# Start-up weight loads gathered onto the sync queue, and the order of the router-share and query/key matmuls in the pipeline's first steps

A Trainium2 kernel in raw Bass, reviewed for correctness before it was run.

## The reference

~~~python
import numpy as np
import jax
import jax.numpy as jnp
def _softmax(x, axis=-1):
    return jax.nn.softmax(x, axis=axis)
def _gelu(x):
    return jax.nn.gelu(x, approximate=True)
def _silu(x):
    return jax.nn.silu(x)
def _sigmoid(x):
    return jax.nn.sigmoid(x)
def _layernorm(x, axis=-1, eps=1e-05):
    m = jnp.mean(x, axis=axis, keepdims=True)
    v = jnp.var(x, axis=axis, keepdims=True)
    return (x - m) / jnp.sqrt(v + eps)
def _scatter_add(tgt, idx, src, axis=0):
    return tgt.at[idx].add(src)
def _segment_sum(src, seg, n):
    return jax.ops.segment_sum(src, seg, n)
kernel_name = 'mk_seq_preln_d1_jaxref_r8_98e748'
def setup_inputs(seed: int=0):
    np.random.seed(seed)
    _w = jnp.asarray
    def _L0_attn_setup():
        import jax, jax.numpy as jnp
        import numpy as np
        FEATS = 128
        HEAD = 16
        HEAD_DIM = FEATS // HEAD
        EPS = 1e-12
        def _l2norm(t):
            n = jnp.sqrt(jnp.sum(t * t, axis=-1, keepdims=True))
            return t / jnp.maximum(n, EPS)
        key = jax.random.key(seed)
        ks = jax.random.split(key, 10)
        s = 0.02
        inp = {'x': jax.random.normal(ks[0], (4, 256, FEATS), dtype=jnp.float32), 'Wq': jax.random.normal(ks[1], (FEATS, FEATS), dtype=jnp.float32) * s, 'bq': jnp.zeros((FEATS,), dtype=jnp.float32), 'Wk': jax.random.normal(ks[2], (FEATS, FEATS), dtype=jnp.float32) * s, 'bk': jnp.zeros((FEATS,), dtype=jnp.float32), 'Wv': jax.random.normal(ks[3], (FEATS, FEATS), dtype=jnp.float32) * s, 'bv': jnp.zeros((FEATS,), dtype=jnp.float32), 'Wo': jax.random.normal(ks[4], (FEATS, FEATS), dtype=jnp.float32) * s, 'bo': jnp.zeros((FEATS,), dtype=jnp.float32), 'm': jnp.full((HEAD,), 0.5, dtype=jnp.float32)}
        return inp
    _L0_attn_in = _L0_attn_setup()
    def _L0_ffn_setup():
        import jax, jax.numpy as jnp
        import numpy as np
        B, S, H, E, K = (4, 256, 128, 8, 2)
        F = 4 * H
        key = jax.random.key(seed)
        ks = jax.random.split(key, 6)
        s_h = 1.0 / np.sqrt(H)
        s_f = 1.0 / np.sqrt(F)
        return {'x': jax.random.normal(ks[0], (B, S, H), dtype=jnp.float32), 'Wg': jax.random.uniform(ks[1], (E, H), minval=-s_h, maxval=s_h, dtype=jnp.float32), 'w1': jax.random.uniform(ks[2], (E, H, F), minval=-s_h, maxval=s_h, dtype=jnp.float32), 'b1': jax.random.uniform(ks[3], (E, F), minval=-s_h, maxval=s_h, dtype=jnp.float32), 'w2': jax.random.uniform(ks[4], (E, F, H), minval=-s_f, maxval=s_f, dtype=jnp.float32), 'b2': jax.random.uniform(ks[5], (E, H), minval=-s_f, maxval=s_f, dtype=jnp.float32)}
    _L0_ffn_in = _L0_ffn_setup()
    _d = {'L0_attn_x': _L0_attn_in['x'], 'L0_attn_Wq': _L0_attn_in['Wq'], 'L0_attn_bq': _L0_attn_in['bq'], 'L0_attn_Wk': _L0_attn_in['Wk'], 'L0_attn_bk': _L0_attn_in['bk'], 'L0_attn_Wv': _L0_attn_in['Wv'], 'L0_attn_bv': _L0_attn_in['bv'], 'L0_attn_Wo': _L0_attn_in['Wo'], 'L0_attn_bo': _L0_attn_in['bo'], 'L0_attn_m': _L0_attn_in['m'], 'L0_ffn_Wg': _L0_ffn_in['Wg'], 'L0_ffn_w1': _L0_ffn_in['w1'], 'L0_ffn_b1': _L0_ffn_in['b1'], 'L0_ffn_w2': _L0_ffn_in['w2'], 'L0_ffn_b2': _L0_ffn_in['b2']}
    _x0 = _d['L0_attn_x']
    _d['L0_attn_x'] = jax.random.normal(jax.random.fold_in(jax.random.key(seed), 1), (16, 256, 128), dtype=_x0.dtype)
    del _x0
    return _d
def reference(L0_attn_x, L0_attn_Wq, L0_attn_bq, L0_attn_Wk, L0_attn_bk, L0_attn_Wv, L0_attn_bv, L0_attn_Wo, L0_attn_bo, L0_attn_m, L0_ffn_Wg, L0_ffn_w1, L0_ffn_b1, L0_ffn_w2, L0_ffn_b2):
    def _L0_attn_ref(x, Wq, bq, Wk, bk, Wv, bv, Wo, bo, m):
        import jax, jax.numpy as jnp
        import numpy as np
        FEATS = 128
        HEAD = 16
        HEAD_DIM = FEATS // HEAD
        EPS = 1e-12
        def _l2norm(t):
            n = jnp.sqrt(jnp.sum(t * t, axis=-1, keepdims=True))
            return t / jnp.maximum(n, EPS)
        b, n, f = x.shape
        def proj(W, bias):
            y = x @ W + bias
            return y.reshape(b, n, HEAD, HEAD_DIM).transpose(0, 2, 1, 3)
        q = _l2norm(proj(Wq, bq))
        k = _l2norm(proj(Wk, bk))
        v = proj(Wv, bv)
        sim = jnp.einsum('bhid,bhjd->bhij', q, k)
        sigma_m = jax.nn.sigmoid(m).reshape(1, HEAD, 1, 1)
        scaling = jnp.asarray(n, dtype=x.dtype) ** sigma_m
        attn = sim / scaling
        out = jnp.einsum('bhij,bhjd->bhid', attn, v)
        out = out.transpose(0, 2, 1, 3).reshape(b, n, f)
        return out @ Wo + bo
    def _L0_ffn_ref(x, Wg, w1, b1, w2, b2):
        import jax, jax.numpy as jnp
        import numpy as np
        B, S, H, E, K = (4, 256, 128, 8, 2)
        F = 4 * H
        logits = jnp.einsum('bsh,eh->bse', jax.lax.stop_gradient(x), Wg)
        probs = jax.nn.softmax(logits, axis=-1)
        topk_w, topk_idx = jax.lax.top_k(probs, K)
        h = jnp.einsum('bsh,ehf->bsef', x, w1) + b1
        h = jax.nn.gelu(h, approximate=False)
        eo = jnp.einsum('bsef,efh->bseh', h, w2) + b2
        sel = jnp.take_along_axis(eo, topk_idx[..., None], axis=2)
        out = jnp.sum(topk_w[..., None] * sel, axis=2)
        return out
    x = L0_attn_x
    x = x + _L0_attn_ref(_layernorm(x, axis=-1), L0_attn_Wq, L0_attn_bq, L0_attn_Wk, L0_attn_bk, L0_attn_Wv, L0_attn_bv, L0_attn_Wo, L0_attn_bo, L0_attn_m)
    x = x + _L0_ffn_ref(_layernorm(x, axis=-1), L0_ffn_Wg, L0_ffn_w1, L0_ffn_b1, L0_ffn_w2, L0_ffn_b2)
    return x
_drawn_inputs = setup_inputs
def setup_inputs(seed=0):
    import zlib
    import numpy as np
    out = dict(_drawn_inputs(seed))
    spreads = {'L0_attn_bq': (0.0, 0.597),
     'L0_attn_bk': (0.0, 0.298),
     'L0_attn_bv': (0.0, 0.297),
     'L0_attn_bo': (0.0, 0.1),
     'L0_attn_m': (0.5, 0.6)}
    factors = {'L0_attn_Wk': 3.393, 'L0_attn_Wv': 3.557, 'L0_ffn_b1': 8.0, 'L0_ffn_b2': 6.768}
    for name, (base, spread) in spreads.items():
        noise = np.random.default_rng([zlib.crc32(name.encode()), seed]).standard_normal(out[name].shape)
        drawn = base * np.exp(spread * noise) if base else spread * noise
        out[name] = jnp.asarray(drawn.astype(out[name].dtype))
    for name, factor in factors.items():
        out[name] = (out[name] * factor).astype(out[name].dtype)
    return out
~~~

## The kernel before

This version passed the check below.

Parts that the change does not touch are left out, as marked.

~~~python
from contextlib import ExitStack
import numpy as np
import concourse.bass as bass
from concourse import mybir
P = 128
F32 = mybir.dt.float32
F32R = mybir.dt.float32r
BF16 = mybir.dt.bfloat16
I32 = mybir.dt.int32
ALU = mybir.AluOpType
ACT = mybir.ActivationFunctionType
AX = mybir.AxisListType.X
LN_EPS = 1e-5
L2_EPS = 1e-12
def moe_block(nc, x, Wq, bq, Wk, bk, Wv, bv, Wo, bo, m, Wg, w1, b1, w2, b2, out, xs, ys):
    NB, S, D = x.shape
    HEADS = m.shape[0]
    HD = D // HEADS
    E, _, F = w1.shape
    FC = F // P
    K = 2
    T = NB * S
    NT = T // P
    G = 4
    NG = NT // G
    BG = G * P // S
    TB = S // P
    REGION = T + P
    ROW = D + 1
    NS = K * NT + E - 1
    ESH = (E - 1).bit_length()
    U = 8
    NR = (NS + 1) // U
    SENT_OUT = K * T
    assert D == P and (NS + 1) % U == 0 and NG % 2 == 0 and NG >= 4 and E == NG
    x_v = x.rearrange("b (u p) f -> p (b u) f", p=P)
    out_v = out.rearrange("b (u p) f -> p (b u) f", p=P)
    ys_v = ys.rearrange("(k t p) f -> p k t f", k=K, p=P)
    with ExitStack() as ctx:
        def sb(name, shape, dt=F32):
            return ctx.enter_context(nc.sbuf_tensor(name, shape, dt))
        def pb(name, shape, dt=F32):
            return ctx.enter_context(nc.psum_tensor(name, shape, dt))
        def sem(name):
            return ctx.enter_context(nc.semaphore(name))
# ... lines 46 to 53 left out
        b2bc = sb("b2bc", [P, E, D])
        bobc = sb("bobc", [P, D])
        bocol = sb("bocol", [P, 1])
        wqk = sb("wqk", [P, 2 * D])
        wv = sb("wv", [P, D])
        wog = sb("wog", [P, D + E])
        wgrow = sb("wgrow", [E, D])
        wgT = sb("wgT", [P, E])
        bog = sb("bog", [P, G, E])
        brow = sb("brow", [1, 3 * D])
        ring = sb("ring", [P, E * F])
        b1row = ring[0:1, :].rearrange("p (e f) -> p e f", e=E)
        mcol = sb("mcol", [P, 1])
        ident = sb("ident", [P, P])
# ... lines 68 to 149 left out
        R = 4
# ... lines 151 to 167 left out
        s_xin = [sem(f"s_xin{i}") for i in range(3)]
        s_wa = sem("s_wa")
        s_wb = sem("s_wb")
        s_w2 = sem("s_w2")
        s_b2 = sem("s_b2")
# ... lines 173 to 175 left out
        s_cf = sem("s_cf")
        s_ea = sem("s_ea")
        s_eb = sem("s_eb")
        s_hm = sem("s_hm")
        s_pw = sem("s_pw")
        s_w = sem("s_w")
        s_ws = sem("s_ws")
        s_bo = sem("s_bo")
        s_w2h = sem("s_w2h")
        s_w2l = sem("s_w2l")
# ... lines 186 to 192 left out
        s_psX = sem("s_psX")
        s_xnT = sem("s_xnT")
        s_psQK = sem("s_psQK")
        s_sq = sem("s_sq")
# ... lines 197 to 232 left out
        s_pos = sem("s_pos")
        s_sp = sem("s_sp")
        s_slot = sem("s_slot")
        s_carry = sem("s_carry")
        s_scat = [sem(f"s_scat{i}") for i in range(2)]
        s_cnt = sem("s_cnt")
        s_tb = sem("s_tb")
        s_ptab = sem("s_ptab")
        s_tab = sem("s_tab")
        s_pad = sem("s_pad")
        s_pad2 = sem("s_pad2")
        s_dt = sem("s_dt")
        s_dlog = sem("s_dlog")
        s_elog = sem("s_elog")
        s_gt = sem("s_gt")
        s_gate = sem("s_gate")
        s_xt = [sem(f"s_xt{i}") for i in range(U)]
        s_psXT = sem("s_psXT")
        s_xTh = sem("s_xTh")
        s_xTl = sem("s_xTl")
        s_psH = sem("s_psH")
        s_h = sem("s_h")
        s_psHT = sem("s_psHT")
        s_hTh = sem("s_hTh")
        s_hTl = sem("s_hTl")
        s_psY = sem("s_psY")
        s_yl = sem("s_yl")
        s_y = sem("s_y")
        s_back = [sem(f"s_back{i}") for i in range(U)]
        s_yb = [sem(f"s_yb{i}") for i in range(R)]
        s_o0 = sem("s_o0")
        s_o1 = sem("s_o1")
        s_o = sem("s_o")
        s_out = sem("s_out")
        block = ctx.enter_context(nc.Block())
        def after(eng, s, v):
            if not isinstance(v, int) or v > 0:
                eng.wait_ge(s, v)
        def run_groups(eng, step):
            step(0, None, None, None, None, 0)
            step(1, 0, None, None, None, 1)
            step(2, 1, 0, None, None, 0)
            step(3, 2, 1, 0, None, 1)
            with eng.Fori(2, NG // 2) as i:
                for p in range(2):
                    n = i * 2 + p
                    step(n, n - 1, n - 2, n - 3, n - 4, p)
            step(None, NG - 1, NG - 2, NG - 3, NG - 4, 0)
            step(None, None, NG - 1, NG - 2, NG - 3, 1)
            step(None, None, None, NG - 1, NG - 2, 0)
            step(None, None, None, None, NG - 1, 1)
        def run_slots(one, eng, packed=False):
            def round(s0, i):
                e = []
                if packed:
                    v = eng.value_load(epack[0:1, bass.ds(i, 1)], min_val=0, max_val=E ** U - 1)
                    e = [(v >> (ESH * j)) & (E - 1) for j in range(U)]
                for b in range(U):
                    if not (isinstance(s0, int) and s0 + b >= NS):
                        one(s0 + b, b, i, e)
            round(0, 0)
            with eng.Fori(1, NR - 1) as i:
                round(i * U, i)
            round((NR - 1) * U, NR - 1)
        def norm_range(gn, gd):
            n = gn + 1 if gn is not None else gd + 5
            return 0 if gn is not None else G, 2 * G if gd is not None else G, n
        def prepared(gn):
            first, banks = {1: (0, [psX, psQ, psO[:, 0:512]]), 2: (3, [psX, psQ, psKV]), 3: (6, [psX, psQ])}[gn]
            return [(first + k, bank) for k, bank in enumerate(banks)]
        def pads(eng, experts, s):
            eng.wait_ge(s_ptab, 1)
            at = [eng.value_load(ptab[0:1, e:e + 1], min_val=0, max_val=E * REGION - P) for e in experts]
            for r in at:
                eng.dma_start(xs[bass.ds(r, P), :], padrow[:]).then_inc(s, 16)
        def tiles_of(t, g):
            return t[:, bass.ds(g * G, G)]
        @block.sync
        def _(sp):
            def vector(v):
                return v.rearrange("(a f) -> a f", a=1)
            sp.dma_start(xin[:, 0:G, :], x_v[:, 0:G, :]).then_inc(s_xin[0], 16)
            sp.dma_start(wgrow[:], Wg).then_inc(s_ea, 16)
            sp.dma_start(wqk[:, 0:D], Wq).then_inc(s_wa, 16)
            sp.dma_start(wqk[:, D:2 * D], Wk).then_inc(s_wa, 16)
            sp.dma_start(brow[0:1, 0:D], vector(bq)).then_inc(s_ea, 16)
            sp.dma_start(brow[0:1, D:2 * D], vector(bk)).then_inc(s_ea, 16)
            sp.dma_start(brow[0:1, 2 * D:3 * D], vector(bv)).then_inc(s_ea, 16)
            sp.dma_start(xin[:, G:2 * G, :], x_v[:, G:2 * G, :]).then_inc(s_xin[1], 16)
            sp.wait_ge(s_ea, 16 * 5)
            sp.wait_ge(s_wa, 16 * 3)
            sp.wait_ge(s_bo, 16 * 2)
            sp.dma_start(w1s[:], w1.rearrange("e d f -> d e f")).then_inc(s_wb, 16)
            sp.dma_start(xin[:, 2 * G:NT, :], x_v[:, 2 * G:NT, :]).then_inc(s_xin[2], 16)
            sp.dma_start(w2s[:].rearrange("p e (c d) -> p e c d", c=FC),
                         w2.rearrange("e (c p) d -> p e c d", p=P)).then_inc(s_w2, 16)
            sp.dma_start(b2bc[:], b2.partition_broadcast(P)).then_inc(s_b2, 16)
            sp.wait_ge(s_zero, 2)
            sp.dma_start(xs[E * REGION:E * REGION + P, :], padrow[:]).then_inc(s_pad, 16)
            sp.sem_inc(s_free, 2)
            with sp.Fori(0, NG // 2 - 1) as i:
                for p in range(2):
                    sp.wait_ge(s_scat[p], (i + 1) * (16 * G * K))
                    sp.sem_inc(s_free, 1)
            pads(sp, range(E // 2), s_pad)
            sp.wait_ge(s_tab, 1)
            sp.wait_ge(s_pad, 16 * (E // 2 + 1))
            sp.wait_ge(s_pad2, 16 * (E - E // 2))
            sp.wait_ge(s_w1r, E)
            for p in range(2):
                sp.wait_ge(s_scat[p], NG // 2 * 16 * G * K)
            def load(s, b, i, e):
                after(sp, s_back[b], 16 * i)
                r = sp.value_load(rtab[0:1, bass.ds(s, 1)], min_val=0, max_val=E * REGION)
                sp.dma_start(xt[:, b, :], xs[bass.ds(r, P), :]).then_inc(s_xt[b], 16)
            run_slots(load, sp)
            for b in range(U):
                sp.wait_ge(s_back[b], 16 * ((NS - 1 - b) // U + 1))
            for c in range(NG):
                if c >= R:
                    sp.wait_ge(s_o, c - R + 1)
                for k in range(K):
                    sp.dma_start(yback[:, c % R, k], ys_v[:, k, c * G:(c + 1) * G, :]).then_inc(s_yb[c % R], 16)
            sp.wait_ge(s_out, 16 * NG)
        @block.gpsimd
        def _(pool):
            pool.memset(ident[:], 0.0)
            pool.memset(negmean[:], -1.0 / D)
            pool.memset(onerow[:], 1.0 / D)
            pool.memset(eps[:], LN_EPS)
            pool.memset(headmask[:], 1.0)
            pool.memset(tri[:], 1.0)
            pool.memset(padrow[:], 0.0)
            pool.memset(ones[:], 1.0)
            pool.memset(onee[:], 1.0)
            pool.memset(scratch[:], 0.0)
            pool.memset(etabf[:], 0.0)
            for j in range(U):
                pool.memset(powers[0:1, j:j + 1], float(E ** j))
            pool.memset(seen[:], 0.0).then_inc(s_zero, 1)
            pool.wait_ge(s_zero, 1)
            pool.affine_select(out=ident[:], in_=ident[:], compare_op=ALU.not_equal, fill=1.0, base=0,
                               pattern=[[-1, P]], channel_multiplier=1)
            pool.affine_select(out=tri[:], in_=tri[:], compare_op=ALU.is_ge, fill=0.0, base=-1,
                               pattern=[[1, P]], channel_multiplier=-1)
            hm = headmask[:].rearrange("p (h d) -> p h d", h=HEADS)
            pool.affine_select(out=hm, in_=hm, compare_op=ALU.is_ge, fill=0.0, base=0,
                               pattern=[[-HD, HEADS], [0, HD]], channel_multiplier=1).then_inc(s_const, 1)
            pool.wait_ge(s_const, 1)
            pool.affine_select(out=hm, in_=hm, compare_op=ALU.is_ge, fill=0.0, base=HD - 1,
                               pattern=[[HD, HEADS], [0, HD]], channel_multiplier=-1).then_inc(s_const, 1)
            pool.iota(padrow[:, D:ROW].bitcast(I32), pattern=[[0, 1]], base=SENT_OUT,
                      channel_multiplier=0).then_inc(s_zero, 1)
            pool.iota(enumi[:], pattern=[[0, G], [0, K], [1, E]], base=0, channel_multiplier=0)
            pool.iota(regbasei[:], pattern=[[0, G], [REGION, E]], base=0, channel_multiplier=0)
            pool.iota(dest[:], pattern=[[P, NT], [T, K]], base=0, channel_multiplier=1)
            pool.iota(sidxi[:], pattern=[[1, NS]], base=0, channel_multiplier=0).then_inc(s_iota, 1)
            pool.wait_ge(s_bo, 32)
            for c in range(3):
                pool.wait_ge(s_xin[c], 16)
                n = G if c < 2 else NT - 2 * G
                t0 = c * G
                for q in range(t0, t0 + n, G):
                    pool.tensor_tensor(x2[:, q:q + G, :], xin[:, q:q + G, :],
                                       bobc[:].unsqueeze(1).to_broadcast([P, G, D]), ALU.add).then_inc(s_xb, 1)
            for e in range(E):
                pool.wait_ge(s_w1, e + 1)
                pool.tensor_tensor(w1s[0:1, e, :], w1s[0:1, e, :], b1row[0:1, e, :], ALU.add).then_inc(s_w1r, 1)
            for e in range(E):
                pool.wait_ge(s_w2h, e + 1)
                pool.tensor_tensor(w2p[:, e, :, 1, :], w2s[:, e, :].rearrange("p (c d) -> p c d", c=FC),
                                   w2p[:, e, :, 0, :].bitcast(F32), ALU.subtract).then_inc(s_w2l, 1)
            xs_bound = pool.to_reg(E * REGION - 1)
            ys_bound = pool.to_reg(K * T - 1)
            def carry_wait(n):
                after(pool, s_carry, n)
                pool.tensor_tensor(scratch[0:1, 1:2], scratch[0:1, 0:1], scratch[0:1, 0:1], ALU.add).then_inc(s_carry, 1)
            def step(gn, ga, gb, gc, gd, p):
                if gd is not None:
                    pool.wait_ge(s_slot, gd + 1)
                    pool.wait_ge(s_row, gd + 1)
                    carry_wait(gd)
                    for j in range(G):
                        for k in range(K):
                            pool.indirect_dma_start(
                                out=xs, out_offset=bass.IndirectOffsetOnAxis(ap=slot[:, p, j, k:k + 1], axis=0),
                                in_=row[:, p, j, k, :], in_offset=None,
                                bounds_check=xs_bound, oob_is_err=False).then_inc(s_scat[p], 16)
            run_groups(pool, step)
            def put(s, b, i, e):
                pool.wait_ge(s_y, s + 1)
                carry_wait(s + NG)
                pool.indirect_dma_start(
                    out=ys, out_offset=bass.IndirectOffsetOnAxis(ap=xt[:, b, D:ROW].bitcast(I32), axis=0),
                    in_=y[:, b, :], in_offset=None,
                    bounds_check=ys_bound, oob_is_err=False).then_inc(s_back[b], 16)
            run_slots(put, pool)
        @block.tensor
        def _(pe):
            def centred(dst, src, bias):
                mm = pe.matmul(dst, negmean[:], src, start=True, stop=bias is None)
                if bias is not None:
                    mm = pe.matmul(dst, onerow[:], bias, start=False, stop=True)
                return mm
            pe.wait_ge(s_zero, 2)
            pe.wait_ge(s_const, 2)
            pe.wait_ge(s_ea, 16 * 5)
            pe.transpose(psQ[:, 0:E], wgrow[:], ident[0:E, 0:E]).then_inc(s_pw, 1)
            pe.transpose(psX[:, 0:D], wog[:, 0:D], ident[:]).then_inc(s_pw, 1)
            pe.wait_ge(s_wa, 16 * 3)
            centred(psQK[:, 0:2 * D], wqk[:], brow[0:1, 0:2 * D]).then_inc(s_pw, 1)
            centred(psO[:, 0:D], wv[:], brow[0:1, 2 * D:3 * D]).then_inc(s_pw, 1)
            pe.wait_ge(s_ws, 1)
            centred(psG[:, 0:E], wgT[:], None).then_inc(s_pw, 1)
            pe.wait_ge(s_w, 3)
            pe.wait_ge(s_ws, 3)
            pe.matmul(psKV[:, 0:E], woT[:], wgT[:], start=True, stop=True)
            pe.matmul(psKV[:, E:2 * E], borep[:], wgT[:], start=True, stop=True).then_inc(s_pw, 1)
            def step(gn, ga, gb, gc, gd, p):
                if ga is not None:
                    pe.wait_ge(s_xn, ga + 1)
                    after(pe, s_xnT, ga)
                    if isinstance(ga, int) and ga == 0:
                        pe.wait_ge(s_ws, 2)
                    if isinstance(ga, int) and ga in (1, 2):
                        pe.wait_ge(s_w1, 3 * ga)
                    for j in range(G):
                        mm = pe.transpose(psX[:, j * P:(j + 1) * P], xn[:, 1 - p, j, :], ident[:])
                    mm.then_inc(s_psX, 1)
                if gb is not None:
                    pe.wait_ge(s_qk, gb + 1)
                    after(pe, s_mt, gb)
                    if isinstance(gb, int) and gb == 1:
                        pe.wait_ge(s_w1, 6)
                    if isinstance(gb, int) and gb == 0:
                        pe.wait_ge(s_ws, 5)
                    for b in range(BG):
                        for t in range(TB):
                            mm = pe.matmul(psXK[:, b * D:(b + 1) * D], xn[:, p, b * TB + t, :],
                                           qk[:, p, b * TB + t, D:2 * D], start=t == 0, stop=t == TB - 1)
                    mm.then_inc(s_psXK, 1)
                if gb is not None:
                    after(pe, s_gm, gb)
                elif gd is not None:
                    pe.wait_ge(s_gm, NG)
                if ga is not None:
                    pe.wait_ge(s_xnT, ga + 1)
                    if isinstance(ga, int) and ga == 0:
                        pe.wait_ge(s_w, 3)
                    after(pe, s_ux, ga)
                    for j in range(G):
                        mm = pe.matmul(psUX[:, j, :], xnT[:, j, :], wgT[:], start=True, stop=True)
                    mm.then_inc(s_psU, 1)
                if gd is not None:
                    pe.wait_ge(s_mask, gd + 1)
                    after(pe, s_seen, gd)
                    after(pe, s_pos, gd)
                    pe.matmul(psPos, tri[:], mask[:], start=True, stop=False)
                    for j in range(G - 1):
                        pe.matmul(psPos[:, j + 1:G, :], ones[:], mask[:, j:j + 1, :].to_broadcast([P, G - 1 - j, E]),
                                  start=False, stop=False)
                    pe.matmul(psPos, ones[:], seen[:].unsqueeze(1).to_broadcast([P, G, E]),
                              start=False, stop=True).then_inc(s_psPos, 1)
                if ga is not None:
                    after(pe, s_qk, ga)
                    for j in range(G):
                        mm = pe.matmul(psQK[:, j * 2 * D:(j + 1) * 2 * D], xnT[:, j, :], wqk[:], start=True, stop=True)
                    mm.then_inc(s_psQK, 1)
                if gb is not None:
                    pe.wait_ge(s_xk, gb + 1)
                    pe.matmul(psMT, wv[:], xk[:], start=True, stop=True).then_inc(s_psMT, 1)
                    after(pe, s_qT, gb)
                    for j in range(G):
                        mm = pe.transpose(psQ[:, j * P:(j + 1) * P], qk[:, p, j, 0:D], ident[:])
                    mm.then_inc(s_psQ, 1)
                    pe.wait_ge(s_mt, gb + 1)
                    if ga is not None:
                        pe.wait_ge(s_ux, ga + 1)
                    if gd is not None:
                        pe.wait_ge(s_pos, gd + 1)
                    for b in range(BG):
                        mm = pe.matmul(psGM[:, b, :], mt[:, b * D:(b + 1) * D], wog[:], start=True, stop=True)
                    mm.then_inc(s_psGM, 1)
                    pe.wait_ge(s_qT, gb + 1)
                    pe.wait_ge(s_gm, gb + 1)
                    if isinstance(gb, int) and gb == 0:
                        pe.wait_ge(s_w1, 3)
                    after(pe, s_x2, gb)
                    for j in range(G):
                        mm = pe.matmul(psO4[:, j // 2, j % 2, :], qT[:, j, :], gm[:, j // TB, :], start=True, stop=True)
                    mm.then_inc(s_psO, 1)
                if isinstance(gn, int) and gn in (1, 2, 3):
                    pe.wait_ge(s_w1b, 1)
                    if gb is not None:
                        pe.wait_ge(s_qT, gb + 1)
                    for e, bank in prepared(gn):
                        centred(bank[:], w1s[:, e, :], None).then_inc(s_psW, 1)
                    if gn == 3:
                        pe.wait_ge(s_w1, E)
            run_groups(pe, step)
            pe.wait_ge(s_seen, NG)
            pe.wait_ge(s_pos, NG)
            pe.matmul(psCnt, ones[:, 0:1], seen[:], start=True, stop=True).then_inc(s_cnt, 1)
            pe.wait_ge(s_tab, 1)
            pe.wait_ge(s_w1h, E)
            pe.wait_ge(s_w1l, E)
            pe.wait_ge(s_w2l, E)
            def turn_in(s, b, i):
                q = b % 2
                pe.wait_ge(s_xt[b], (i + 1) * 16)
                after(pe, s_xTl, s - 1)
                pe.transpose(psXT[q], xt[:, b, 0:D], ident[:]).then_inc(s_psXT, 1)
            def up(s, b, e):
                q = b % 2
                pe.wait_ge(s_xTl, s + 1)
                after(pe, s_h, s - 1)
                pe.matmul(psH[q], xTh[:, q, :], w1h[:, bass.ds(e, 1), :], start=True, stop=False)
                pe.matmul(psH[q], xTh[:, q, :], w1l[:, bass.ds(e, 1), :], start=False, stop=False)
                pe.matmul(psH[q], xTl[:, q, :], w1h[:, bass.ds(e, 1), :], start=False, stop=True).then_inc(s_psH, 1)
            def turn_h(s, b):
                q = b % 2
                pe.wait_ge(s_h, s + 1)
                after(pe, s_hTl, s - 1)
                for c in range(FC):
                    mm = pe.transpose(psHT[q][:, c * P:(c + 1) * P], h[:, q, c * P:(c + 1) * P], ident[:])
                mm.then_inc(s_psHT, 1)
            def down(s, b, e):
                q = b % 2
                pe.wait_ge(s_hTl, s + 1)
                after(pe, s_y, s - 1)
                for c in range(FC):
                    at, w = slice(c * P, (c + 1) * P), c * 2 * D
                    pe.matmul(psY[q], hTh[:, q, at], w2hl[:, bass.ds(e, 1), w:w + 2 * D], start=c == 0, stop=False)
                for c in range(FC):
                    at, w = slice(c * P, (c + 1) * P), c * 2 * D
                    mm = pe.matmul(psY[q][:, 0:D], hTl[:, q, at], w2hl[:, bass.ds(e, 1), w:w + D],
                                   start=False, stop=c == FC - 1)
                mm.then_inc(s_psY, 1)
            turn_in(0, 0, 0)
            turn_in(1, 1, 0)
            def expert(s):
                return pe.value_load(etab[0:1, bass.ds(s, 1)], min_val=0, max_val=E - 1)
            late = {}
            def one(s, b, i, e):
                static = isinstance(s, int)
                if static and s == 0:
                    up(0, 0, e[1])
                if not (static and s + 2 >= NS):
                    turn_in(s + 2, (b + 2) % U, i + (b + 2) // U)
                if not (static and s + 1 >= NS):
                    up(s + 1, (b + 1) % U, e[b + 2] if b + 2 < U else late[b + 1])
                turn_h(s, b)
                if not (static and s == 0):
                    down(s - 1, (b - 1) % U, e[b])
                if b in (U - 4, U - 3) and not (static and s + 3 >= NS):
                    late[b + 3] = expert(s + 3)
                if static and s == NS - 1:
                    down(s, b, e[b + 1])
            run_slots(one, pe, True)
        @block.scalar
        def _(act):
            act.dma_start(mcol[:], m.rearrange("(h a) -> h a", a=1).to_broadcast([HEADS, HD])).then_inc(s_hm, 16)
            act.dma_start(wog[:, 0:D], Wo).then_inc(s_ea, 16)
            act.dma_start(wv[:], Wv).then_inc(s_wa, 16)
            act.dma_start(bocol[:], bo.rearrange("(f a) -> f a", a=1)).then_inc(s_bo, 16)
            act.dma_start(bobc[:], bo.partition_broadcast(P)).then_inc(s_bo, 16)
            act.dma_start(b1row[:], b1.rearrange("e f -> (e f)").rearrange("(a e f) -> a e f", a=1, e=E)).then_inc(s_wb, 16)
            act.wait_ge(s_hm, 16)
            act.activation(mcol[:], mcol[:], ACT.Exp, scale=-1.0).then_inc(s_eb, 1)
            act.wait_ge(s_eb, 3)
            act.activation(mcol[:], mcol[:], ACT.Exp, scale=-float(np.log(S))).then_inc(s_eb, 1)
            def step(gn, ga, gb, gc, gd, p):
                if ga is not None:
                    act.wait_ge(s_psX, ga + 1)
                    act.copy(xnT[:], psX[:].rearrange("p (g t) -> p g t", g=G)).then_inc(s_xnT, 1)
                if gb is not None:
                    act.wait_ge(s_psXK, gb + 1)
                    act.copy(xk[:], psXK).then_inc(s_xk, 1)
                if gn is not None or gd is not None:
                    lo, hi, n = norm_range(gn, gd)
                    act.wait_ge(s_var, n)
                    act.activation(std[:, lo:hi], var[:, lo:hi], ACT.Sqrt, bias=eps[:, 0:1], scale=1.0 / D).then_inc(s_std, 1)
                if ga is not None:
                    act.wait_ge(s_psQK, ga + 1)
                    after(act, s_n2r, ga)
                    act.activation(sq[:].rearrange("p a d -> p (a d)"), psQK[:], ACT.Square).then_inc(s_sq, 1)
                if gb is not None:
                    act.wait_ge(s_psQ, gb + 1)
                    act.copy(qT[:], psQ[:].rearrange("p (g t) -> p g t", g=G)).then_inc(s_qT, 1)
                    act.wait_ge(s_psGM, gb + 1)
                    if gn is not None:
                        act.wait_ge(s_shift, n)
                    act.copy(gm[:], psGM).then_inc(s_gm, 1)
                elif gn is not None:
                    act.wait_ge(s_shift, n)
                if ga is not None:
                    act.wait_ge(s_n2, ga + 1)
                    act.activation(nrm[:], n2[:], ACT.Sqrt).then_inc(s_nrm, 1)
                if gn is not None:
                    for j in range(G):
                        a = act.activation(xn[:, p, j, :], tiles_of(xin, gn)[:, j, :], ACT.Identity,
                                           bias=shift[:, j:j + 1], scale=rstd[:, j:j + 1])
                    a.then_inc(s_xn, 1)
                if gd is not None:
                    act.wait_ge(s_free, gd + 1)
                    if gn is None:
                        act.wait_ge(s_shift, n)
                    act.copy(warm[:, 0:1], eps[:])
                if gd is not None:
                    for j in range(G):
                        a = act.activation(row[:, p, j, :, 0:D], tiles_of(x2, gd)[:, j:j + 1, :].to_broadcast([P, K, D]),
                                           ACT.Identity, bias=shift[:, G + j:G + j + 1], scale=rstd[:, G + j:G + j + 1])
                    a.then_inc(s_row, 1)
                if isinstance(gc, int) and gc >= NG - 2:
                    for e in range((gc - NG + 2) * E // 2, (gc - NG + 3) * E // 2):
                        act.wait_ge(s_w1r, e + 1)
                        act.copy(w1h[:, e, :], w1s[:, e, :]).then_inc(s_w1h, 1)
                if isinstance(gn, int) and gn in (2, 3):
                    if gn == 2:
                        act.wait_ge(s_w2, 16)
                    for e in range((gn - 2) * E // 2, (gn - 1) * E // 2):
                        act.copy(w2p[:, e, :, 0, :], w2s[:, e, :].rearrange("p (c d) -> p c d", c=FC)).then_inc(s_w2h, 1)
            run_groups(act, step)
            pads(act, range(E // 2, E), s_pad2)
            act.wait_ge(s_dlog, 1)
            act.activation(dlog[:], dlog[:], ACT.Exp).then_inc(s_elog, 1)
            act.activation(warm[:, 1:2], eps[:], ACT.Gelu)
            def turned_in(s, b):
                act.wait_ge(s_psXT, s + 1)
                after(act, s_psH, s - 1)
                act.copy(xTh[:, b % 2, :], psXT[b % 2]).then_inc(s_xTh, 1)
            def high(s, b):
                act.wait_ge(s_psHT, s + 1)
                after(act, s_psY, s - 1)
                act.copy(hTh[:, b % 2], psHT[b % 2][:]).then_inc(s_hTh, 1)
            turned_in(0, 0)
            turned_in(1, 1)
            def one(s, b, i, e):
                act.wait_ge(s_psH, s + 1)
                after(act, s_psHT, s - 1)
                act.activation(h[:, b % 2, :], psH[b % 2], ACT.Gelu).then_inc(s_h, 1)
                if not (isinstance(s, int) and s + 2 >= NS):
                    turned_in(s + 2, b)
                high(s, b)
            run_slots(one, act)
            act.wait_ge(s_gate, 1)
            for c in range(NG):
                act.wait_ge(s_yb[c % R], (c // R + 1) * 16 * K)
                for j in range(G):
                    o = yback[:, c % R, 1, j, :]
                    a = act.mul(o, o, gate[:, 1, c * G + j:c * G + j + 1])
                a.then_inc(s_o1, 1)
                if c >= 1:
                    act.wait_ge(s_o, c)
# ... lines 687 to 690 left out
        def _(dve):
# ... lines 692 to 700 left out
            def weights():
# ... lines 702 to 704 left out
                dve.tensor_copy(woT[:], psX[:, 0:D]).then_inc(s_ws, 1)
                dve.wait_ge(s_bo, 32)
                dve.tensor_copy(borep[:], bocol[:].to_broadcast([P, P])).then_inc(s_ws, 1)
                dve.wait_ge(s_pw, 3)
                dve.tensor_tensor(wqk[:], psQK[:, 0:2 * D], wqk[:], ALU.add).then_inc(s_w, 1)
                dve.wait_ge(s_pw, 4)
                dve.tensor_tensor(wv[:], psO[:, 0:D], wv[:], ALU.add).then_inc(s_w, 1)
                dve.wait_ge(s_pw, 5)
                dve.tensor_tensor(wgT[:], psG[:, 0:E], wgT[:], ALU.add).then_inc(s_w, 1)
                dve.wait_ge(s_pw, 6)
                dve.tensor_copy(wog[:, D:D + E], psKV[:, 0:E]).then_inc(s_ws, 1)
                dve.tensor_copy(bog[:], psKV[:, E:2 * E].unsqueeze(1).to_broadcast([P, G, E])).then_inc(s_ws, 1)
                dve.wait_ge(s_eb, 4)
# ... lines 718 to 721 left out
            def step(gn, ga, gb, gc, gd, p):
                if isinstance(ga, int) and ga == 0:
                    weights()
                normed = gn is not None or gd is not None
                if normed:
                    lo, hi, n = norm_range(gn, gd)
                    if gn is not None:
                        if isinstance(gn, int):
                            dve.wait_ge(s_xin[min(gn, 2)], 16)
                        for j in range(G):
# ... lines 732 to 811 left out
                if gb is not None:
                    dve.wait_ge(s_psMT, gb + 1)
                    dve.tensor_tensor(mt[:].rearrange("p (b f) -> p b f", b=BG),
                                      psMT.rearrange("p (b f) -> p b f", b=BG),
                                      headmask[:].unsqueeze(1).to_broadcast([P, BG, D]), ALU.mult).then_inc(s_mt, 1)
                if isinstance(ga, int) and ga == 0:
                    dve.wait_ge(s_wb, 32)
                    dve.tensor_tensor(w1s[0:1], w1s[0:1], b1row, ALU.subtract).then_inc(s_w1b, 1)
                if ga is not None:
                    dve.wait_ge(s_sq, ga + 1)
# ... lines 822 to 830 left out
                    dve.tensor_tensor(qk[:, 1 - p].rearrange("p g (h d) -> p (g h) d", d=HD),
                                      psQK[:].rearrange("p (a d) -> p a d", d=HD),
                                      rn[:].unsqueeze(2).to_broadcast([P, G * 2 * HEADS, HD]), ALU.mult).then_inc(s_qk, 1)
                if isinstance(gn, int) and gn in (1, 2, 3):
                    for e, bank in prepared(gn):
                        dve.wait_ge(s_psW, e + 1)
# ... lines 837 to 899 left out
            def one(s, b, i, e):
                static = isinstance(s, int)
                if not (static and s + 2 >= NS):
                    turned_in(s + 2, b)
                if not (static and s < 2):
                    result_high(s - 2, (b - 2) % U)
                low(s, b)
                if not (static and s == 0):
                    result(s - 1, (b - 1) % U, i if b else i - 1, e[b])
                if static and s == NS - 1:
                    result_high(s - 1, (b - 1) % U)
                    result(s, b, i, e[b + 1])
# ... lines 912 to 925 left out
NAMES = ["x", "Wq", "bq", "Wk", "bk", "Wv", "bv", "Wo", "bo", "m"]
FFN = ["Wg", "w1", "b1", "w2", "b2"]
def kernel(**inputs):
# ... lines 929 to 932 left out
    for name in [f"L0_attn_{n}" for n in NAMES] + [f"L0_ffn_{n}" for n in FFN]:
        a = np.ascontiguousarray(inputs[name])
        arrays[f"in_{name}"] = a
        args.append(nc.dram_tensor(f"in_{name}", a.shape, mybir.dt.from_np(a.dtype), kind="ExternalInput").ap())
    nb, s, d = inputs["L0_attn_x"].shape
    e = inputs["L0_ffn_w1"].shape[0]
    args.append(nc.dram_tensor("out", (nb, s, d), F32, kind="ExternalOutput").ap())
    args.append(nc.dram_tensor("xs", (e * (nb * s + P) + P, d + 1), F32).ap())
    args.append(nc.dram_tensor("ys", (2 * nb * s, d), F32).ap())
# ... lines 942 to 945 left out
~~~

## The change

The change takes the loads of Wo, Wv, both copies of bo and b1 off the ScalarE queue and issues them from the sync queue. ScalarE can then begin its exponentials at once, and the b1 and w1 loads wait until the small weights have landed. On TensorE, while the group pipeline is still filling, the query/key projection is issued before the small router product, so the squares and norms that depend on it start sooner. Once the position stage is active, the earlier order of router product, positions and projection is kept.

~~~diff
--- before.py
+++ after.py
@@ -316,13 +316,18 @@
             sp.dma_start(wqk[:, 0:D], Wq).then_inc(s_wa, 16)
             sp.dma_start(wqk[:, D:2 * D], Wk).then_inc(s_wa, 16)
             sp.dma_start(brow[0:1, 0:D], vector(bq)).then_inc(s_ea, 16)
             sp.dma_start(brow[0:1, D:2 * D], vector(bk)).then_inc(s_ea, 16)
+            sp.dma_start(wog[:, 0:D], Wo).then_inc(s_ea, 16)
             sp.dma_start(brow[0:1, 2 * D:3 * D], vector(bv)).then_inc(s_ea, 16)
+            sp.dma_start(wv[:], Wv).then_inc(s_wa, 16)
+            sp.dma_start(bocol[:], bo.rearrange("(f a) -> f a", a=1)).then_inc(s_bo, 16)
+            sp.dma_start(bobc[:], bo.partition_broadcast(P)).then_inc(s_bo, 16)
             sp.dma_start(xin[:, G:2 * G, :], x_v[:, G:2 * G, :]).then_inc(s_xin[1], 16)
             sp.wait_ge(s_ea, 16 * 5)
             sp.wait_ge(s_wa, 16 * 3)
             sp.wait_ge(s_bo, 16 * 2)
+            sp.dma_start(b1row[:], b1.rearrange("e f -> (e f)").rearrange("(a e f) -> a e f", a=1, e=E)).then_inc(s_wb, 16)
             sp.dma_start(w1s[:], w1.rearrange("e d f -> d e f")).then_inc(s_wb, 16)
             sp.dma_start(xin[:, 2 * G:NT, :], x_v[:, 2 * G:NT, :]).then_inc(s_xin[2], 16)
             sp.dma_start(w2s[:].rearrange("p e (c d) -> p e c d", c=FC),
                          w2.rearrange("e (c p) d -> p e c d", p=P)).then_inc(s_w2, 16)
@@ -474,16 +479,18 @@
                 if gb is not None:
                     after(pe, s_gm, gb)
                 elif gd is not None:
                     pe.wait_ge(s_gm, NG)
-                if ga is not None:
+                def share_of_x():
                     pe.wait_ge(s_xnT, ga + 1)
                     if isinstance(ga, int) and ga == 0:
                         pe.wait_ge(s_w, 3)
                     after(pe, s_ux, ga)
                     for j in range(G):
                         mm = pe.matmul(psUX[:, j, :], xnT[:, j, :], wgT[:], start=True, stop=True)
                     mm.then_inc(s_psU, 1)
+                if ga is not None and gd is not None:
+                    share_of_x()
                 if gd is not None:
                     pe.wait_ge(s_mask, gd + 1)
                     after(pe, s_seen, gd)
                     after(pe, s_pos, gd)
@@ -493,12 +500,17 @@
                                   start=False, stop=False)
                     pe.matmul(psPos, ones[:], seen[:].unsqueeze(1).to_broadcast([P, G, E]),
                               start=False, stop=True).then_inc(s_psPos, 1)
                 if ga is not None:
+                    pe.wait_ge(s_xnT, ga + 1)
+                    if isinstance(ga, int) and ga == 0:
+                        pe.wait_ge(s_w, 3)
                     after(pe, s_qk, ga)
                     for j in range(G):
                         mm = pe.matmul(psQK[:, j * 2 * D:(j + 1) * 2 * D], xnT[:, j, :], wqk[:], start=True, stop=True)
                     mm.then_inc(s_psQK, 1)
+                    if gd is None:
+                        share_of_x()
                 if gb is not None:
                     pe.wait_ge(s_xk, gb + 1)
                     pe.matmul(psMT, wv[:], xk[:], start=True, stop=True).then_inc(s_psMT, 1)
                     after(pe, s_qT, gb)
@@ -591,13 +603,8 @@
             run_slots(one, pe, True)
         @block.scalar
         def _(act):
             act.dma_start(mcol[:], m.rearrange("(h a) -> h a", a=1).to_broadcast([HEADS, HD])).then_inc(s_hm, 16)
-            act.dma_start(wog[:, 0:D], Wo).then_inc(s_ea, 16)
-            act.dma_start(wv[:], Wv).then_inc(s_wa, 16)
-            act.dma_start(bocol[:], bo.rearrange("(f a) -> f a", a=1)).then_inc(s_bo, 16)
-            act.dma_start(bobc[:], bo.partition_broadcast(P)).then_inc(s_bo, 16)
-            act.dma_start(b1row[:], b1.rearrange("e f -> (e f)").rearrange("(a e f) -> a e f", a=1, e=E)).then_inc(s_wb, 16)
             act.wait_ge(s_hm, 16)
             act.activation(mcol[:], mcol[:], ACT.Exp, scale=-1.0).then_inc(s_eb, 1)
             act.wait_ge(s_eb, 3)
             act.activation(mcol[:], mcol[:], ACT.Exp, scale=-float(np.log(S))).then_inc(s_eb, 1)
~~~

## The check

The check is the build for the chip, then a run in the instruction-level simulator with its race detector on. The run must end, and the outputs must be finite and agree with the reference within bounds. The ways it can end:

A. it passes
B. a data race: two accesses to the same memory (SBUF, PSUM or DRAM) that nothing orders, a PSUM bank conflict among them
C. a semaphore race: a wait that different increments can meet, or an increment or clear that is not ordered with a wait and can change what the wait sees
D. deadlock or hang: instructions wait on each other for ever, whether the build finds the cycle, the simulator stops, or the run times out
E. NaN or inf turns up in an output or on the way
F. wrong values: finite, but they differ from the reference by more than the check allows
G. a read of memory that was never written or still holds another tile's data, or an access out of bounds
H. the build refuses the kernel: no space, an operand or instruction that the hardware rules do not allow, or a check of the builder such as low-precision accumulation
I. the chip stops the program with an error

## The review, before the run

**Counts on the moved loads.**
- `s_ea` still has five DMAs (wgrow, bq, bk, Wo, bv), and the visible waits are for `16 * 5`.
- `s_wa` has Wq, Wk, Wv against `16 * 3`.
- `s_bo` has bocol and bobc against 32.
- `s_wb` has b1row and w1s against `dve.wait_ge(s_wb, 32)`.

Every visible wait asks for the full total, so completion order inside a semaphore does not matter and no wait can be met by the wrong increment.

**Hang from the new position of b1row.** It now follows sp's waits on `s_ea`, `s_wa` and `s_bo`. All DMAs that raise those three are issued earlier on the same queue and need no compute engine. `s_zero` is waited on later, and Pool raises it without needing sp. ScalarE's first exponential needs only `s_hm`. No cycle.

**`ring` / b1row.** DVE reads it after `s_wb` reaches 32. Pool reads it after `s_w1`, which DVE raises later. `yback` has ring's size (4·2·4·128 = 8·512); what it aliases is in a line left out. It is loaded after sp's `s_w1r` wait for E. A later b1row write narrows its live range, and no earlier user could have coexisted with the old unguarded load.

**PE order.** Only steps with `ga` set and `gd` None change: `step(1, 0, ...)`, `step(2, 1, 0, ...)`, `step(3, 2, 1, 0, ...)`. In the Fori and the tail, `gd` is set wherever `ga` is. There `share_of_x()` runs once in its old place, and only a redundant `s_xnT` wait is added. No path calls it twice or skips it.

**What psQK lost by moving ahead.** It used to inherit three waits from the router product.
- `s_xnT >= ga + 1` is restated.
- `s_w >= 3` at ga 0 is restated. It covers DVE's last read of the psQK bank in `weights()` and the update of `wqk`.
- `s_ux >= ga` is not restated, but it concerns psUX. psQK is 4·256 = 1024 floats, two whole banks, and is guarded by `after(pe, s_qk, ga)`. For ga = 1 and 2 that wait is already met by psXK's `s_qk >= gb + 1`.

**psUX bank.** The waits suggest that psUX, psPos and psGM share a bank. `after(pe, s_gm, gb)` still precedes psUX, and `after(pe, s_ux, ga)` is inside the helper. psGM still waits for `s_ux >= ga + 1`, and psUX is still issued before psGM. psPos is absent in the three changed steps. The start flag on psUX can clear only its own bank, and no accumulation is open there.

**xnT reuse.** The last reader in the changed steps is now psUX instead of psQK. ScalarE overwrites xnT only after `s_psX` of the next group, from transposes PE issues after both. The Trainium skill's TensorE page says matmuls start and complete in program order, so this holds.

**Hang from the swapped order.** In step 1, PE needs `s_xnT` 1 and `s_w` 3, then issues psQK and psUX with no DVE wait between them. In steps 2 and 3 the waits on `s_qk` and `s_ux` ahead of psQK and psUX name the previous group, which DVE finishes one step earlier. If DVE reads psUX before the norms it waits for one more batch of matmuls, which do not depend on that read. ScalarE's square needs only psQK and the previous `s_n2r`.

**w1 banks.** `prepared(1)` overwrites psX, psQ and psO after PE has seen `s_xnT` 1 and `s_w` 3. In step 1 both are now waited on before psQK, still ahead of it.

**Build and numerics.** The DMA shapes are unchanged, and sync already does a partition broadcast for b2. `mm` and `j` are local to the helper. Arithmetic and operands are identical.

**Least trust.** DVE's psUX read lies in lines left out. If it leaned on `s_sq` instead of `s_psU`, the swap would expose a race. The dedicated `s_psU` increment makes that unlikely.

Chances: A 93%, B 2.5%, C 1%, D 1.5%, E 0.3%, F 0.7%, G 0.3%, H 0.5%, I 0.2%.

Forecast: A

## The result

The version passed the check.

## Which parts matter

Each of these was run through the same check:

- the change without its part at lines 320 to 321 (from `sp.dma_start(brow[0:1, 2 * D:3 * D], vector(bv)).then_inc(s_ea, 16)`) of the kernel before: deadlocked ("DeadlockException: Deadlock detected! / simulate(): machine quiescent with 40 timeline(s) still parked — deadlock: /   core 0 I-2740: parked on SemWait { wait: SyncWait { sync_type: semaphore, id: 127, ant_name: Some("s_psX"), wait_mode: sem_ge_imm, wait_value: Some(1), wait_reg: None }, receive_overhead_ns: 8 }")
- the change without its part at lines 325 to 325 (from `sp.dma_start(w1s[:], w1.rearrange("e d f -> d e f")).then_inc(s_wb, 16`) of the kernel before: deadlocked ("DeadlockException: Deadlock detected! / simulate(): machine quiescent with 41 timeline(s) still parked — deadlock: /   core 0 I-2750: parked on SemWait { wait: SyncWait { sync_type: semaphore, id: 132, ant_name: Some("s_n2"), wait_mode: sem_ge_imm, wait_value: Some(1), wait_reg: None }, receive_overhead_ns: 8 }")
- the change without its part at lines 501 to 599 (from `if gb is not None:`) of the kernel before: failed with a data race ("RaceCondition: Single-core race (core 0) / WRITE(wog) without proper synchronization with prior op WRITE(wog) that updates s_ea to 32, but this WRITE only waited on s_ea >= 0. Both are SDMA packets (numbered per (queue, engine) ring, over the whole run, in the order their producers registered them): prior is packets on HWDGE queue of Activation (qActDynamicHW) engines 0,1,2,3,4,5,6,7,8,9,10,11,12,13,14,15 (#1 on engine 0); current is packets on HWDGE queue of SP (qSPDynamicHW) engines 0,1,2,3,4,5,6,7,8,9,10,11,12,13,14,15 (#6 on engine 0): different DMA ")

## Why

The change has two halves. The runs test the moved loads directly. They test the matmul order only through the pass of the whole change.

**Totals of the load semaphores.** The loads moved from ScalarE to sync, and the totals stayed the same.
- `s_ea` gets five DMAs (wgrow, bq, bk, Wo, bv), against `sp.wait_ge(s_ea, 16 * 5)` and `pe.wait_ge(s_ea, 16 * 5)`.
- `s_wa` gets three DMAs, `s_bo` two and `s_wb` two.
- The visible waits ask for full totals, so completion order inside one semaphore does not matter.

**A load missing from sync.** The run without the part at lines 320 to 321 deadlocked, with a wait on `s_psX` >= 1 parked. Whether that part holds only Wo or the other three loads as well, `s_ea` stops at 64.
- PE's wait for 80 stands in its preamble, ahead of the group transposes that raise `s_psX`.
- ScalarE's `act.wait_ge(s_psX, ga + 1)` comes in the step with `ga` = 0. ScalarE therefore waits for PE, and PE waits for an increment that no engine issues.
- Sync parks at its own `s_ea` wait too.

**b1row.** The run without its load also deadlocked, with a wait on `s_n2` >= 1 parked. With only w1s left, `s_wb` stops at 16.
- DVE's `dve.wait_ge(s_wb, 32)` stands ahead of `dve.wait_ge(s_sq, ga + 1)` in the same step.
- ScalarE's `act.wait_ge(s_n2, ga + 1)` follows its own square. The `s_n2` increment is in lines left out; that it follows DVE's wait is inferred.

**A load issued twice.** The run without the part at lines 501 to 599 kept the ScalarE loads next to the new ones. It failed with a race between two writes of `wog`, one from each queue. The tool says that the second "only waited on s_ea >= 0". Deleting the old copies is therefore as necessary as adding the new ones. That part also dropped `if gd is None: share_of_x()`, but the run stopped on `wog`, so it says nothing about that call.

**b1row behind three waits.** Every DMA that raises `s_ea`, `s_wa` and `s_bo` is issued earlier on the same queue and needs no compute engine. Sync cannot block itself there.

**Order on PE.** The order changes only in the steps with `ga` set and `gd` None: `step(1, 0, None, None, None, 1)`, `step(2, 1, 0, None, None, 0)` and `step(3, 2, 1, 0, None, 1)`. In the loop and in the first tail step `gd` is set, and `share_of_x()` keeps its old place; those steps gain a second `s_xnT` wait, which the helper's own wait has already met. Each group gets exactly one `s_psU` increment either way.

**What keeps psQK safe.** The added `pe.wait_ge(s_xnT, ga + 1)` is the wait that matters. Without it, the psQK matmuls of those three steps could read `xnT` before ScalarE's copy (not run). The added `s_w` wait was already met, because PE's preamble has `pe.wait_ge(s_w, 3)` before `run_groups`. The psQK buffer keeps `after(pe, s_qk, ga)`.

**What keeps psUX safe.** `after(pe, s_ux, ga)` moved with the helper. `after(pe, s_gm, gb)` still stands ahead of it, and `pe.wait_ge(s_ux, ga + 1)` still stands ahead of psGM. In the printed code `xnT` is rewritten only after the next group's `s_psX`, which comes from transposes that PE issues after both readers.

**Not settled.** DVE's read of psUX, the bank layout and what shares memory with `ring` are in lines left out. The pass with the race detector on covers them as a whole. No run isolates the new matmul order.

## On a chip

The pass does not show that the new load placement or matmul order is any faster on a chip; no timing is shown. The Trainium skill's page "DMA: Bandwidth & Descriptors" says that completion is not FIFO per issuing engine and that only the full count means the data has landed. By the code, the visible waits on the moved loads ask for full totals, so chip completion order should not matter there (not run).

## The review in hindsight

The forecast was right. Two steps decided it. One was the count of each load semaphore against its full total. The other was the list of the waits that psQK "used to inherit" from the router product. The runs with a load part left out bear out the first step: a missing load hangs and a doubled one races. The review counted that each load is issued once on sync, but did not say outright that the ScalarE copies had to go.

One point was incomplete. It wrote "`s_w >= 3` at ga 0 is restated. It covers DVE's last read of the psQK bank" without saying that this wait is already met. PE's preamble already has `pe.wait_ge(s_w, 3)` before the psKV matmuls, so the new line adds nothing. Of the two restated waits, the `s_xnT` one is the one that carries weight in the reordered steps. This did not affect the letter.

Its place of least trust, DVE's read of psUX, is in lines left out, and no run tests that read alone.

## What to carry to other kernels

When a load moves from one engine's queue to another, count it once on the new queue and none on the old one, and compare each semaphore's total with every wait on it: a missing load hung here, and a duplicate was a write-write race. When an instruction moves ahead of another on the same engine, list the waits it used to inherit and check whether each is restated, already met earlier in program order, or irrelevant. A parked wait in a deadlock report can stand far downstream of the starved semaphore, so trace back to the first wait whose total cannot be reached.
